# A change to a kernel

A Trainium2 kernel in raw Bass. Each change is traced through the code before it is run; then its result is given, and at the end why.

## The inputs

From the reference program:

~~~python
kernel_name = 'mk_seq_preln_d4_jaxref_r8_244b53'
~~~

The reference program's inputs, by name, type and shape:

~~~text
L0_attn_x: float32 [1, 2048, 128]
L0_attn_W_Q: float32 [16, 64, 128]
L0_attn_b_Q: float32 [16, 64]
L0_attn_W_K: float32 [16, 64, 128]
L0_attn_b_K: float32 [16, 64]
L0_attn_W_V: float32 [16, 64, 128]
L0_attn_b_V: float32 [16, 64]
L0_attn_W_O: float32 [16, 128, 64]
L0_attn_b_O: float32 [128]
L0_ffn_wg: float32 [128, 8]
L0_ffn_W: float32 [8, 128, 128]
L0_ffn_b: float32 [8, 128]
L1_attn_w_q: float32 [128, 1024]
L1_attn_w_k: float32 [128, 1024]
L1_attn_w_v: float32 [128, 1024]
L1_attn_w_u: float32 [1024, 128]
L1_attn_b_u: float32 [128]
L1_ffn_W_r: float32 [128, 128]
L1_ffn_W_k: float32 [128, 128]
L1_ffn_W_v: float32 [128, 128]
L1_ffn_mu_r: float32 [128]
L1_ffn_mu_k: float32 [128]
L2_attn_q_weight: float32 [128, 16, 8]
L2_attn_v_weight: float32 [128, 16, 8]
L2_attn_out_w: float32 [128, 128]
L2_attn_out_b: float32 [128]
L2_ffn_W1: float32 [512, 128]
L2_ffn_b1: float32 [512]
L2_ffn_W2: float32 [128, 512]
L2_ffn_b2: float32 [128]
L3_attn_ext_w1: float32 [5, 128, 64]
L3_attn_ext_b1: float32 [5, 64]
L3_attn_ext_w2: float32 [5, 64]
L3_attn_ext_b2: float32 [5]
L3_attn_qkv_w: float32 [128, 3072]
L3_attn_out_w: float32 [1024, 128]
L3_attn_out_b: float32 [128]
L3_attn_faw: float32 [16, 5]
L3_ffn_w1: float32 [512, 128]
L3_ffn_b1: float32 [512]
L3_ffn_w2: float32 [128, 512]
L3_ffn_b2: float32 [128]
~~~

## The kernel

This version passes the check below. Parts that the changes do not touch are left out, as marked.

~~~python
from contextlib import ExitStack
import numpy as np
import concourse.bass as bass
from concourse import mybir
F32 = mybir.dt.float32
F32R = mybir.dt.float32r
BF16 = mybir.dt.bfloat16
ALU = mybir.AluOpType
ACT = mybir.ActivationFunctionType
AX = mybir.AxisListType
P = 128
T = 2048
D = 128
NT = T // P
CH = 512
NC = T // CH
TPC = CH // P
HEADS, DH = 16, 64
PAIRS = HEADS // 2
QUADS = PAIRS // 2
E_EXP = 8
CAP = T // E_EXP
FF = 512
NJ = FF // P
# ... lines 25 to 31 left out
NF, FH = 5, 64
ROW_M, ROW_B, ROW_R, ROW_C = 0, 2, 4, 11
MAXB, OUT, MISC = 4, 6, 7
RING = 8
def at_least(engine, sem, value):
    if not (isinstance(value, int) and value <= 0):
# ... lines 38 to 45 stand in the diff
        for i in range(1, QUADS - 1):
            stage(i, 0, (True, True, True), main=True, prep=True, tail=True)
            stage(i, 1, (True, True, True), main=True, prep=True, tail=True)
    else:
        with fori(1, QUADS - 1) as i:
            stage(i, 0, (True, True, True), main=True, prep=True, tail=True)
            stage(i, 1, (True, True, True), main=True, prep=True, tail=True)
    stage(QUADS - 1, 0, (True, True, True), main=True, prep=True, tail=True)
    stage(QUADS - 1, 1, (True, True, True), main=True, prep=False, tail=True)
class Layer:
    def __init__(self, n, causal, scale, biased, featured):
        self.n, self.causal, self.scale = n, causal, scale
        self.biased, self.featured = biased, featured
        self.loads = 2 if biased else 1
        self.rows = 4 if featured else 0
        self.steps = []
        for c in range(NC):
            for j in range(0, TPC * (c + 1) if causal else NT, 2):
                two = [(jj, max(jj - TPC * c, 0) * P if causal else 0, causal and jj >= TPC * c) for jj in (j, j + 1)]
# ... lines 65 to 69 left out
        for k, (c, two) in enumerate(self.steps):
# ... lines 71 to 79 left out
        self.base = 0 if causal else 1
        self.units = []
        if featured:
            self.units.append([("tile0",)])
# ... lines 84 to 97 left out
        self.U = len(self.units)
        self.relus_to, self.tops_to = [0], [0]
        for u in self.units:
            plain = u[0][0] == "tile0"
            self.relus_to.append(self.relus_to[-1] + (0 if plain else 1))
            self.tops_to.append(self.tops_to[-1] + (1 if plain else 2 * len(u)))
        self.NR, self.NTOP = self.relus_to[-1], self.tops_to[-1]
        last_at = 8 if causal else 20
        full = [u for u in range(self.U) if self.units[u][0][0] != "tile0"]
        self.unit_at = {u: last_at - (len(full) - 1 - n_) for n_, u in enumerate(full)}
        if featured:
            self.unit_at[0] = self.unit_at[1]
        if causal:
            self.qk = [("Q", 0), ("K", 0), ("Q", 1), ("K", 1), ("K", 2), ("Q", 2), ("Q", 3), ("K", 3)]
            qk_at, v_at = (0, 1, 5, 6, 11, 12, 16, 18), (5, 6, 11, 12)
            mt_at, den_at, v_slot, wait = (-5, -3, 3, 10), (4, 8, 14, 21), 1, 3
        else:
            self.qk = [("K", 0), ("K", 1), ("K", 2), ("K", 3), ("Q", 0), ("Q", 1), ("Q", 2), ("Q", 3)]
            qk_at, v_at = (0, 1, 3, 4, 5, 8, 9, 11), (12, 13, 16, 17)
            mt_at, den_at, v_slot, wait = (-2, 6, 14, 22), (10, 18, 26, 34), 0, 4
        op_at = [k + wait + 1 for k in den_at]
        self.jobs = [(k - self.K, 0, kind, c) for k, (kind, c) in zip(qk_at, self.qk)]
        self.jobs += [(k - self.K, v_slot, "V", c) for c, k in enumerate(v_at)]
# ... lines 121 to 126 stand in the diff
    def here(self, items, k, main, prep, tail):
        found = []
        for item in items:
            for rel, on in ((0, main), (1, prep), (-1, tail)):
                if on and item[0] == k - rel * self.K:
                    found.append((item[1], rel, *item[2:]))
        return sorted(found, key=lambda f: f[0])
# ... lines 134 to 139 stand in the diff
            if found:
                return found[-1]
        return None
    def qk_index(self, kind, c):
        return self.qk.index((kind, c))
    def qk_needed(self, t):
        last = t // TPC if self.causal else NC - 1
        return max([self.qk_index("Q", t // TPC)] + [self.qk_index("K", c) for c in range(last + 1)]) + 1
    def chunk_units(self, c):
        return max(u for u, segs in enumerate(self.units) for g in segs
                   if g[0] == "seg" and g[1] // TPC == c and g[6]) + 1
    def k_needed(self, t):
# ... lines 152 to 157 stand in the diff
            return ctx.enter_context(nc.sbuf_tensor(name, shape, dt))
        def sem(name):
            return ctx.enter_context(nc.semaphore(name))
        x = sb("x", [P, NT, D])
        yT = sb("yT", [P, T + 2])
        Qh = [sb(f"Qh_{p}", [P, T], F32R) for p in range(2)]
        Ql = [sb(f"Ql_{p}", [P, T], F32R) for p in range(2)]
        Kh = [sb(f"Kh_{p}", [P, T], F32R) for p in range(2)]
        Kl = [sb(f"Kl_{p}", [P, T], F32R) for p in range(2)]
        Kd = [sb(f"Kd_{p}", [P, T // 2], F32R) for p in range(2)]
        V = [sb(f"V_{p}", [P, NT, P]) for p in range(2)]
        auxQ = [sb(f"auxQ_{p}", [P, T], BF16) for p in range(2)]
        auxK = sb("auxK", [P, T], BF16)
        work = sb("work", [P, 2 * RING, CH])
# ... lines 172 to 178 stand in the diff
        oN = sb("oN", [P, CH])
        den = sb("den", [P, CH])
        dcomp = sb("dcomp", [16, CH // 8])
        rcomp = sb("rcomp", [16, CH // 8])
        rden = sb("rden", [P, CH])
        wqk = [sb(f"wqk_{p}", [P, 2 * P]) for p in range(2)]
        wv = [sb(f"wv_{p}", [P, P]) for p in range(2)]
        wo = [sb(f"wo_{p}", [P, D]) for p in range(2)]
        bqk = sb("bqk", [P, 2, 2])
        bvT = sb("bvT", [P, PAIRS])
        ident = sb("ident", [P, P])
        masks = sb("masks", [P, 6, P], BF16)
        negb = sb("negb", [P, CH], BF16)
        selq = sb("selq", [P, P], BF16)
        mk0 = sb("mk0", [P, P], BF16)
        before = sb("before", [P, P])
# ... lines 195 to 230 left out
        wo_all = work[:, 12:14, :].rearrange("p a (u d) -> p (a u) d", d=D)
        bv_all = work[:, 14:16, :].rearrange("p a (u d) -> p (a u) d", d=P)
        masks_in = work[:, 0:2, :].rearrange("p a q -> p (a q)")
# ... lines 234 to 239 stand in the diff
        dve_step = sem("dve_step")
        consts_ready = sem("consts_ready")
        bv_ready = sem("bv_ready")
# ... lines 243 to 246 left out
        yt_ready = sem("yt_ready")
# ... lines 248 to 279 left out
        A[2]["bias_in"] = sem("bias_in")
        aux_ready = sem("aux_ready")
        aux_in = sem("aux_in")
        cleared, masks_ready = sem("cleared"), sem("masks_ready")
# ... lines 284 to 319 left out
        def _(sp):
# ... lines 321 to 324 left out
            def attention(L):
                s = A[L.n]
                K = L.K
                def load_pair(h, p):
                    sp.dma_start(wqk[p][:], a[f"wqk_{L.n}"][:, bass.ds(h * 2 * P, 2 * P)]).then_inc(s["wqk_in"], 16)
                    if L.biased:
                        sp.dma_start(bqk[:, p, :], a["L0_bqk"][bass.ds(h * P, P), :]).then_inc(s["wqk_in"], 16)
                    sp.dma_start(wv[p][:], a[f"wv_{L.n}"][:, bass.ds(h * P, P)]).then_inc(s["wv_in"], 16)
                def load_out(h, p):
                    sp.dma_start(wo[p][:], a[wouts[L.n]][bass.ds(h * P, P), :]).then_inc(s["wo_in"], 16)
                def load_bias(h, p):
                    for h2 in range(2):
                        sp.dma_start(bT[p][h2 * TPC:(h2 + 1) * TPC, :, :],
                                     brow_dram[bass.ds(2 * h + h2, 1), :].rearrange("o (c r q) -> (o r) c q", c=NC, r=TPC))\
                            .then_inc(s["bias_in"], 16)
                        sp.dma_start(auxQ[p][h2 * DH + ROW_B:h2 * DH + ROW_B + 2, :],
                                     bparts_dram[bass.ds(2 * h + h2, 1), :, :].rearrange("o m t -> (o m) t"))\
                            .then_inc(s["bias_in"], 16)
                def max_rows(h, c, p):
                    sp.wait_ge(s["mt_ready"], NC * h + c + 1)
                    at_least(sp, s["mrow_done"], 64 * (NC * h + c))
                    for h2 in range(2):
                        for m in range(2):
                            row = h2 * DH + ROW_M + m
                            sp.dma_start(auxQ[p][row:row + 1, c * CH:(c + 1) * CH].rearrange("o (r q) -> o r q", q=P),
                                         mrow[h2 * TPC:(h2 + 1) * TPC, c % 2, m, :]).then_inc(s["mrow_done"], 16)
                def sums_out(h, c):
                    sp.wait_ge(s["den_ready"], NC * h + c + 1)
                    for h2 in range(2):
                        sp.dma_start(dcomp[h2 * 8:(h2 + 1) * 8, :],
                                     den[h2 * DH:h2 * DH + 1, :].rearrange("o (r q) -> o r q", r=8)).then_inc(s["comp_in"], 16)
                def inverse_in(h, c):
                    sp.wait_ge(s["inv_ready"], NC * h + c + 1)
                    sp.dma_start(rden_dram.rearrange("h (r q) -> (h r) q", r=8), rcomp[:]).then_inc(s["inv_out"], 16)
                    sp.wait_ge(s["inv_out"], 16 * (NC * h + c + 1))
                    for h2 in range(2):
                        sp.dma_start(rden[head(h2), :], rden_dram[h2:h2 + 1, :].to_broadcast([DH, CH])).then_inc(s["rden_in"], 16)
                def stage(i, p, prev, main, prep, tail):
                    n = 2 * i + p
                    par = {0: p, 1: 1 - p, -1: 1 - p}
                    loads_next = n + 2 < PAIRS
                    for k in range(K):
                        if k == 0:
                            if main and loads_next:
                                sp.wait_ge(s["wqk_in"], 16 * L.loads * (n + 2))
                                sp.wait_ge(s["wv_in"], 16 * (n + 2))
                                if L.causal:
                                    sp.wait_ge(s["lo_ready"], 8 * n + 8)
# ... lines 373 to 380 stand in the diff
                        if k == 8 and main and prep:
                            at_least(sp, s["op_ready"], NC * n)
                            load_out(n + 1, 1 - p)
                        for _, rel, kind, c in L.here(L.jobs, k, main, prep, tail):
                            if kind == "mt":
                                max_rows(n + rel, c, par[rel])
                            elif kind == "den":
                                sums_out(n + rel, c)
# ... lines 389 to 399 stand in the diff
            sp.wait_ge(A[0]["x_added"], NC * PAIRS)
            attention(LAYERS[1])
            sp.wait_ge(A[1]["x_added"], NC * PAIRS)
            sp.wait_ge(F[0]["f_psum"], NC)
            sp.dma_start(work[:, 8:8 + NC, :].rearrange("p c q -> p (c q)"), a["c_aux"]).then_inc(aux_in, 16)
            for c in range(NC):
                sp.wait_ge(br_ready, c + 1)
                sp.dma_start(brow_dram[:, c * CH:(c + 1) * CH], brow).then_inc(br_out, 16)
                sp.wait_ge(bp_ready, 2 * c + 2)
                sp.dma_start(bparts_dram[:, :, c * CH:(c + 1) * CH], bparts).then_inc(br_out, 16)
            sp.wait_ge(br_out, 32 * NC)
            sp.wait_ge(aux_ready, 1)
            attention(LAYERS[2])
            sp.wait_ge(F[1]["f_used"], NC)
            sp.dma_start(out.rearrange("b (t p) d -> p (b t) d", p=P), x[:]).then_inc(out_done, 16)
            sp.wait_ge(out_done, 16)
        @block.tensor
        def _(pe):
            def layernorm(k):
                for t in range(NT):
                    pe.wait_ge(yn_ready, k * NT + t + 1)
                    mm = pe.transpose(ps[:, t // TPC, (t % TPC) * P:(t % TPC + 1) * P],
                                      work[:, t // TPC, (t % TPC) * P:(t % TPC + 1) * P], ident[:])
                    if t % TPC == TPC - 1:
                        mm.then_inc(yt_psum, 1)
            def attention(L):
                s = A[L.n]
                K, U = L.K, L.U
                def mm(o, w, m, start, stop):
                    return pe.matmul(o, w, m, start=start, stop=stop, skip_group_check=True)
                def released(kind, h, c):
                    if kind in ("Q", "K"):
                        pe.wait_ge(s["lo_ready"], 8 * h + L.qk_index(kind, c) + 1)
                    elif kind == "V":
                        pe.wait_ge(s["v_ready"], NC * h + c + 1)
                    elif kind == "mt":
                        pe.wait_ge(s["mv_ready"], 2 * NC * h + 2 * c + 1)
                    elif kind == "den":
# ... lines 438 to 461 stand in the diff
                            ins = mm(ps[head(h2), MISC, :], ones[:, 0:DH], acc[:, c % 2, h2, :], True, True)
                        ins.then_inc(s["den_psum"], 1)
                    else:
                        if c == 0:
# ... lines 466 to 473 stand in the diff
                    j, q0, diag = tiles[two]
                    at_least(pe, s["p_ready"], 2 * K * n + 2 * k - 1 + two)
                    keys = slice(j * P, (j + 1) * P)
# ... lines 477 to 482 left out
                    if diag:
                        for m in range(2):
                            for h2 in range(2):
# ... lines 486 to 501 stand in the diff
                        odd = L.causal and ends and t % 2 == 0
                        w = (nb - 1 if odd else nb) * P
                        if w:
# ... lines 505 to 542 stand in the diff
                    c, tiles = L.steps[k]
                    if k == L.first[c]:
                        at_least(pe, s["o_ready"], NC * n + c)
# ... lines 546 to 552 left out
                def stage(i, p, prev, main, prep, tail):
# ... lines 554 to 559 left out
                    def jobs(k, slot):
# ... lines 561 to 566 left out
                    for k in range(K):
                        units = L.unit_here(k, main, prep)
# ... lines 569 to 577 left out
                        for u, rel in units:
                            if L.units[u][0][0] == "tile0":
                                if L.featured:
                                    pe.wait_ge(s["bias_in"], 64 * (n + rel) + 64)
# ... lines 582 to 585 left out
                            if L.units[u][0][0] != "tile0":
# ... lines 587 to 590 left out
                        elif tail and k == 0:
                            values(n - 1, 1 - p, K - 1)
                        jobs(k, 1)
# ... lines 594 to 600 stand in the diff
                released(kind, last, c)
                job("den", last, NC - 1, 1)
                released("den", last, NC - 1)
                job("op", last, NC - 1, 1)
            def experts():
                pe.wait_ge(yt_ready, 2 * NC)
                pe.wait_ge(const_in, 16 * N_CONST)
                for t in range(NT):
                    mm = pe.matmul(ps[:, 0, t * E_EXP:(t + 1) * E_EXP], yv[:, t * P:(t + 1) * P], wg[:],
                                   start=True, stop=True)
                mm.then_inc(lg_ready, 1)
# ... lines 612 to 616 left out
                for t in range(NT):
                    pe.transpose(ps[0:E_EXP, 3 + t % 2, 0:P], small[:, 5, t, :], ident[:]).then_inc(cT_psum, 1)
# ... lines 619 to 621 left out
            def expert_tile(t):
                if t >= 2:
                    pe.wait_ge(x_exp, E_EXP * (t - 2) + E_EXP)
                b0 = 6 if t % 2 == 0 else 0
# ... lines 626 to 630 left out
            def channel_mix():
                for c in range(NC):
# ... lines 633 to 636 left out
                    for t in range(TPC):
                        mm = pe.matmul(ps[:, c % 2, t * P:(t + 1) * P],
# ... lines 639 to 645 left out
            def mix_out(c):
                pe.wait_ge(k_ready, c + 1)
                for t in range(TPC):
                    mm = pe.matmul(ps[:, 4 + c, t * P:(t + 1) * P], work[:, 4 + c, t * P:(t + 1) * P], wmix[:, 2, :],
                                   start=True, stop=True)
                mm.then_inc(mo_psum, 1)
            def l2_attention():
# ... lines 653 to 658 left out
                for c in range(NC):
                    pe.wait_ge(yt_ready, 4 * NC + c + 1)
                    for t in range(TPC):
                        mm = pe.matmul(ps[:, c, t * P:(t + 1) * P], yv[:, (c * TPC + t) * P:(c * TPC + t + 1) * P],
# ... lines 663 to 679 left out
            def mlp_out(n, c):
                s = F[n]
                pe.wait_ge(s["h_ready"], NJ * (c + 1))
                for t in range(TPC):
                    for j in range(NJ):
                        mm = pe.matmul(ps[:, 4 + c, t * P:(t + 1) * P], work[:, j * 4 + c, t * P:(t + 1) * P],
                                       wm[:, 2 * n + 1, j * P:(j + 1) * P], start=(j == 0), stop=(j == NJ - 1))
                mm.then_inc(s["f_psum"], 1)
            def weights():
# ... lines 689 to 691 left out
                for m in range(2):
                    for j in range(NJ):
                        mm = pe.transpose(ps[:, 1 + m, j * P:(j + 1) * P], work[:, 4 + m, j * P:(j + 1) * P], ident[:])
                    mm.then_inc(wT_psum, 1)
                pe.wait_ge(bv_ready, 1)
                for u in range(PAIRS):
                    mm = pe.matmul(ps[:, 7, 0:D], bv_all[:, u, :], wo_all[:, u, :], start=(u == 0), stop=(u == PAIRS - 1))
                mm.then_inc(gam_psum, 1)
            def features():
# ... lines 701 to 703 left out
                for c in range(NC):
                    for m in range(3):
                        M = P if m < 2 else FH
# ... lines 707 to 711 left out
                    for m in range(3):
                        M = P if m < 2 else FH
                        mm = pe.matmul(ps[0:NF, 3, :], w2b[0:M, m, :], work[0:M, m, :], start=(m == 0), stop=(m == 2))
                    mm.then_inc(ft_psum, 1)
# ... lines 716 to 720 left out
            pe.wait_ge(const_in, 16 * N_CONST)
            pe.wait_ge(consts_ready, 1)
            weights()
# ... lines 724 to 736 stand in the diff
            layernorm(4)
            l2_attention()
            layernorm(5)
# ... lines 740 to 747 left out
        def _(act):
            def layernorm(k):
                act.wait_ge(var_ready, k + 1)
                act.activation(sd[:], stats[:, :, 0], ACT.Sqrt).then_inc(sd_ready, 1)
                for c in range(NC):
                    act.wait_ge(yt_psum, k * NC + c + 1)
                    act.activation(yv[:, c * CH:(c + 1) * CH], bank(c), ACT.Copy).then_inc(yt_ready, 1)
            def attention(L):
                s = A[L.n]
                K, U = L.K, L.U
                def copy_out(h, c):
                    act.wait_ge(s["pv_done"], K * h + L.end[c])
                    at_least(act, s["on_ready"], NC * h + c - 1)
                    act.activation(oT[:, c % 2, :], bank(OUT), ACT.Copy).then_inc(s["o_ready"], 1)
                def sums(h, c):
# ... lines 763 to 777 stand in the diff
                def stage(i, p, prev, main, prep, tail):
                    n = 2 * i + p
                    par = {0: p, 1: 1 - p, -1: 1 - p}
                    for k in range(K):
                        jobs = L.here(L.jobs, k, main, prep, tail)
                        if main:
                            for two in range(2):
                                q0 = L.steps[k][1][two][1]
                                e = (2 * k + two) % RING
                                act.wait_ge(s["st_ready"], 2 * K * n + 2 * k + two + 1)
                                back = k - RING // 2
                                summed = L.sums_to[back + 1] if back >= 0 else L.sums_to[K + back + 1] - L.NS
                                at_least(act, s["acc_ready"], L.NS * n + summed)
                                at_least(act, s["pv_done"], K * n + back + 1)
                                act.activation(work[:, 2 * e:2 * e + 2, q0:CH], ps[:, 2 * two:2 * two + 2, q0:CH], ACT.Exp,
                                               scale=L.scale).then_inc(s["p_ready"], 1)
                        for sl, rel, kind, c in jobs:
                            if sl == 0:
                                job(kind, n + rel, c, par[rel])
                        for u, rel in L.unit_here(k, main, prep):
                            if L.units[u][0][0] != "tile0":
                                h = n + rel
                                w = L.units[u][-1][2] + L.units[u][-1][4] * P
                                act.wait_ge(s["md_ready"], L.NR * h + L.relus_to[u] + 1)
                                act.activation(over[:, :, 0:w], ps[:, MAXB:MAXB + 2, 0:w], ACT.Relu).then_inc(s["relu_ready"], 1)
                        for sl, rel, kind, c in jobs:
                            if sl == 1:
# ... lines 805 to 811 stand in the diff
            attention(LAYERS[0])
            layernorm(1)
# ... lines 814 to 823 left out
            for c in range(NC):
                act.wait_ge(r_psum, c + 1)
                act.activation(work[:, 8 + c, :], bank(c % 2), ACT.Sigmoid).then_inc(r_ready, 1)
                act.wait_ge(k_psum, c + 1)
                act.activation(work[:, 12 + c, :], bank(2 + c % 2), ACT.Relu).then_inc(kr_ready, 1)
# ... lines 829 to 837 left out
            for c in range(NC):
                for m in range(3):
                    M = P if m < 2 else FH
# ... lines 841 to 843 left out
                    act.activation(work[0:M, m, :], ps[0:M, m, :], ACT.Gelu, bias=bext[0:M, m:m + 1]).then_inc(ft_ready, 1)
# ... lines 845 to 853 left out
            for m in range(NC * NJ):
                act.wait_ge(F[1]["h_psum"], m + 1)
                c, j = m // NJ, m % NJ
                act.activation(work[:, j * 4 + c, :], bank(m % 4), ACT.Gelu, bias=b1[:, 1, j:j + 1]).then_inc(F[1]["h_ready"], 1)
        @block.gpsimd
        def _(pool):
            for p in range(2):
                pool.memset(auxQ[p][:], 0.0)
# ... lines 862 to 867 stand in the diff
                pool.memset(auxK[h2 * DH:h2 * DH + ROW_R, :], 1.0)
                pool.memset(negb[h2 * DH:h2 * DH + 1, :], -BIG)
                pool.memset(selq[h2 * DH:h2 * DH + 1, 0:NREG], 1.0).then_inc(cleared, 1)
            pool.wait_ge(cleared, 3)
        @block.vector
        def _(dve):
# ... lines 874 to 893 left out
                    dve.wait_ge(yn_ready, (k + 1) * NT)
                    link(dve.tensor_tensor(x[:], x[:], obias[:, bias:bias + 1, :].to_broadcast([P, NT, D]), ALU.add))
# ... lines 896 to 915 stand in the diff
                            dve.scalar_tensor_tensor(mval[:], top, -1.0, bT[p][:, c, :], ALU.mult, ALU.subtract)\
                                .then_inc(s["mv_ready"], 1)
                        else:
                            dve.tensor_scalar(mval[:], top, -1.0, None, ALU.mult).then_inc(s["mv_ready"], 1)
# ... lines 920 to 932 left out
                def normalise(h, c):
# ... lines 934 to 936 left out
                    dve.tensor_tensor(oN[:], oT[:, c % 2, :], rden[:], ALU.mult).then_inc(s["on_ready"], 1)
                def add(n, k):
                    c, tiles = L.steps[k]
                    slots = [2 * ((2 * k + two) % RING) for two in range(2)]
                    done = L.NS * n + L.sums_to[k]
                    for m, op in enumerate(L.sums[k]):
                        if op[0] == "pair":
# ... lines 944 to 946 left out
                            dve.tensor_tensor(acc[:, c % 2, :, q0:CH], work[:, slots[0]:slots[0] + 2, q0:CH],
                                              work[:, slots[1]:slots[1] + 2, q0:CH], ALU.add).then_inc(s["acc_ready"], 1)
# ... lines 949 to 951 left out
                        else:
                            _, two, q0 = op
                            o = acc[:, c % 2, :, q0:CH]
# ... lines 955 to 965 stand in the diff
                    for _, t, col, b, nb, begins, ends in L.units[u]:
                        w = nb * P
                        for h2 in range(2):
                            start = LOWEST if begins else mpart[:, 1, h2, t:t + 1]
                            if L.featured and t == 0 and begins:
# ... lines 971 to 977 stand in the diff
                    par = {0: p, 1: 1 - p, -1: 1 - p}
                    for k in range(K):
                        jobs = L.here(L.jobs, k, main, prep, tail)
                        units = L.unit_here(k, main, prep)
                        for u, rel in units:
                            if L.units[u][0][0] == "tile0":
                                tops(n + rel, u)
                        if main:
                            add(n, k)
                        for sl, rel, kind, c in jobs:
                            if sl == 0:
                                job(kind, n + rel, c, par[rel])
                        for _, rel, kind, c in L.here(L.later, k, main, prep, tail):
                            if kind == "inv":
                                inverse(n + rel, c)
                            else:
                                normalise(n + rel, c)
                        for sl, rel, kind, c in jobs:
                            if sl == 1:
                                job(kind, n + rel, c, par[rel])
# ... lines 998 to 1004 stand in the diff
                dve.wait_ge(s["x_added"], NC * PAIRS)
            def abs_sum(o, w):
                return dve.tensor_reduce(o, w, AX.X, ALU.add, apply_absolute_value=True)
# ... lines 1008 to 1155 left out
            dve.tensor_copy(masks[:].rearrange("p m q -> p (m q)"), masks_in[:, 0:6 * P]).then_inc(masks_ready, 1)
            dve.wait_ge(masks_ready, 1)
            dve.tensor_scalar(mu[:, 2:4], mu[:, 0:2], -1.0, 1.0, ALU.mult, ALU.add)
# ... lines 1159 to 1164 stand in the diff
            experts()
            link(dve.memset(bqk[:], 0.0))
            layernorm(2, bias=1)
# ... lines 1168 to 1226 left out
    tiles = lambda w: w.reshape(NJ, P, D).transpose(1, 0, 2).reshape(P, FF)
# ... lines 1228 to 1250 left out
~~~

## The check

Each version is built for the chip and then run in the instruction-level simulator with its race detector on. The run must end, and the outputs must be finite and agree with the reference within bounds. A version can fail by a data race, a semaphore race, a deadlock, NaN or inf, wrong values, a read of memory that it has not written, or a refusal by the build. The simulator fills memory that was never written with NaN and refuses most reads of bytes that still belong to an earlier tile. The race detector takes semaphore waits and drains, with what follows from them, as order. Queue order serves between TensorE's matmuls and transposes, except in the row-tile case below; on another engine it does not order a compute instruction's write after an earlier compute instruction's read, whatever the distance. It also counts as data races, when nothing orders them, two engines on one PSUM bank and 32-partition quadrant, reads included; two matmuls from different row tiles of one tiling mode into one bank and quadrant; and two Pool instructions in which different Q7 cores both read or both write the same 16 partitions, the cores being counted from each operand's start partition. A wait on an engine's compute instruction covers its earlier compute instructions. Most reads of SBUF or PSUM bytes last written under another tensor's name are refused, padding included.

## Change 1, to the kernel above

~~~diff
--- before.py
+++ after.py
@@ -38,8 +38,8 @@
         engine.wait_ge(sem, value)
 def head(h2):
     return slice(h2 * DH, (h2 + 1) * DH)
-def each_stage(fori, stage):
-    stage(-1, 1, (False, False, False), main=False, prep=True, tail=False)
+def each_stage(fori, opening, stage):
+    opening()
     stage(0, 0, (False, True, False), main=True, prep=True, tail=False)
     stage(0, 1, (True, True, False), main=True, prep=True, tail=True)
     if fori is None:
@@ -121,6 +121,25 @@
         self.jobs += [(k, 0, "mt", c) for c, k in enumerate(mt_at)]
         self.jobs += [(k, 0, "den", c) for c, k in enumerate(den_at)]
         self.jobs += [(k, 0, "op", c) for c, k in enumerate(op_at)]
+        early = [u for u in range(self.U) if self.unit_at[u] < 0]
+        mts = [c for c, k in enumerate(mt_at) if k < 0]
+        self.opening, units = [], list(early)
+        ahead = 2 if causal else 5
+        others = self.qk[ahead:] + [("V", c) for c in range(NC)]
+        for kind, c in self.qk[:ahead]:
+            self.opening.append(("job", kind, c))
+        if featured:
+            self.opening.append(("unit", units.pop(0)))
+        while units or others or mts:
+            while mts and (not units or units[0] >= self.chunk_units(mts[0])):
+                self.opening.append(("job", "mt", mts.pop(0)))
+            ready = not others or all(self.qk_needed(g[1]) <= 8 - sum(o[0] != "V" for o in others)
+                                      for u in units[:1] for g in self.units[u])
+            if units and ready:
+                self.opening.append(("unit", units.pop(0)))
+            if others:
+                self.opening.append(("job", *others.pop(0)))
+        self.n_open = len(early)
         self.later = [(k + 1, 1, "inv", c) for c, k in enumerate(den_at)]
         self.later += [(k + wait, 1, "mul", c) for c, k in enumerate(den_at)]
         self.copies = [(k, 2, "out", c) for c, k in enumerate(self.end)]
@@ -134,6 +153,15 @@
     def unit_here(self, k, main, prep):
         return [(u, rel) for u in range(self.U) for rel, on in ((0, main), (1, prep))
                 if on and self.unit_at[u] == k - rel * self.K]
+    def opening_items(self):
+        jobs, units = 0, 0
+        for item in self.opening:
+            if item[0] == "job":
+                yield (*item, jobs % 4)
+                jobs += 1
+            else:
+                yield (*item, None, MAXB + 2 * (units % 2))
+                units += 1
     def last_job(self, main, prep, tail):
         for k in reversed(range(self.K)):
             found = self.here(self.jobs, k, main, prep, tail)
@@ -152,6 +180,7 @@
         return (t // TPC if self.causal else NC - 1) + 1
 LAYERS = [Layer(0, False, 0.125, True, False), Layer(1, True, 1.0 / 64, False, False),
           Layer(2, False, 0.125, False, True)]
+LN_OF = [0, 2, 6]
 def program(nc, a, out):
     with ExitStack() as ctx:
         def sb(name, shape, dt=F32):
@@ -172,7 +201,7 @@
         acc = sb("acc", [P, 2, 2, CH])
         over = sb("over", [P, 2, CH])
         mpart = sb("mpart", [P, 2, 2, NT])
-        mcol = sb("mcol", [P, NC, 2 * TPC])
+        mcol = sb("mcol", [P, NC, DH])
         mval = sb("mval", [2 * TPC, P])
         mrow = sb("mrow", [2 * TPC, 2, 2, P], BF16)
         oT = sb("oT", [P, 2, CH])
@@ -234,6 +263,8 @@
         ps = ctx.enter_context(nc.psum_tensor("ps", [P, 8, CH], F32))
         def bank(b):
             return ps[:, b, :]
+        def excess_of(b):
+            return over if b == MAXB else work[:, 2 * RING - 2:2 * RING, :]
         yv = yT[:, 1:T + 1]
         const_in = sem("const_in")
         x_in = sem("x_in")
@@ -373,8 +404,6 @@
                                 else:
                                     sp.wait_ge(s["v_ready"], NC * n + NC)
                                 load_pair(n + 2, p)
-                            if not main:
-                                load_out(n + 1, 1 - p)
                         if k == 1 and prep and L.featured:
                             at_least(sp, s["st_ready"], 2 * K * n)
                             load_bias(n + 1, 1 - p)
@@ -389,11 +418,18 @@
                         for _, rel, kind, c in L.here(L.later, k, main, prep, tail):
                             if kind == "inv":
                                 inverse_in(n + rel, c)
-                load_pair(0, 0)
-                sp.wait_ge(s["wqk_in"], 16 * L.loads)
-                sp.wait_ge(s["wv_in"], 16)
-                load_pair(1, 1)
-                each_stage(None, stage)
+                def opening():
+                    load_pair(0, 0)
+                    load_out(0, 0)
+                    if L.featured:
+                        load_bias(0, 0)
+                    sp.wait_ge(s["wqk_in"], 16 * L.loads)
+                    sp.wait_ge(s["wv_in"], 16)
+                    load_pair(1, 1)
+                    for what, kind, c, b in L.opening_items():
+                        if what == "job" and kind == "mt":
+                            max_rows(0, c, 0)
+                each_stage(None, opening, stage)
                 sums_out(PAIRS - 1, NC - 1)
                 inverse_in(PAIRS - 1, NC - 1)
             attention(LAYERS[0])
@@ -438,24 +474,26 @@
                         pe.wait_ge(s["den_ready"], NC * h + c + 1)
                     else:
                         pe.wait_ge(s["x_added"], NC * h + c + 1)
-                def job(kind, h, c, p):
+                def job(kind, h, c, p, b=MISC):
                     if kind in ("Q", "K"):
                         if (kind, c) == L.qk[0]:
                             pe.wait_ge(s["wqk_in"], 16 * L.loads * h + 16 * L.loads)
-                        cols = slice(0, P) if kind == "Q" else slice(P, 2 * P)
-                        pe.matmul(bank(MISC), wqk[p][:, cols], yv[:, c * CH:(c + 1) * CH],
-                                  start=True, stop=True).then_inc(s["proj_ready"], 1)
+                        w = 0 if kind == "Q" else P
+                        for h2 in range(2):
+                            ins = mm(ps[head(h2), b, :], wqk[p][:, w + h2 * DH:w + (h2 + 1) * DH],
+                                     yv[:, c * CH:(c + 1) * CH], True, True)
+                        ins.then_inc(s["proj_ready"], 1)
                     elif kind == "V":
                         if c == 0:
                             pe.wait_ge(s["wv_in"], 16 * h + 16)
                         for t in range(TPC):
-                            ins = pe.matmul(ps[:, MISC, t * P:(t + 1) * P],
-                                            yv[:, (c * TPC + t) * P:(c * TPC + t + 1) * P], wv[p][:],
-                                            start=True, stop=True)
+                            for h2 in range(2):
+                                k0 = (c * TPC + t) * P + h2 * DH
+                                ins = mm(ps[head(h2), b, t * P:(t + 1) * P], yv[:, k0:k0 + DH], wv[p][:], True, True)
                         ins.then_inc(s["v_psum"], 1)
                     elif kind == "mt":
                         pe.wait_ge(s["top_ready"], L.NTOP * h + L.tops_to[L.chunk_units(c)])
-                        pe.transpose(ps[0:2 * TPC, MISC, 0:P], mcol[:, c, :], ident[:]).then_inc(s["mt_psum"], 1)
+                        mm(ps[0:DH, b, 0:P], mcol[:, c, :], ident[:], True, True).then_inc(s["mt_psum"], 1)
                     elif kind == "den":
                         pe.wait_ge(s["acc_ready"], L.NS * h + L.sums_to[L.end[c]])
                         for h2 in range(2):
@@ -466,8 +504,9 @@
                             pe.wait_ge(s["wo_in"], 16 * h + 16)
                         pe.wait_ge(s["on_ready"], NC * h + c + 1)
                         for t in range(TPC):
-                            ins = pe.matmul(ps[:, MISC, t * P:(t + 1) * P], oN[:, t * P:(t + 1) * P], wo[p][:],
-                                            start=True, stop=True)
+                            for h2 in range(2):
+                                k0 = t * P + h2 * DH
+                                ins = mm(ps[head(h2), MISC, t * P:(t + 1) * P], oN[:, k0:k0 + DH], wo[p][:], True, True)
                         ins.then_inc(s["op_ready"], 1)
                 def scores(n, p, k, two):
                     c, tiles = L.steps[k]
@@ -486,16 +525,16 @@
                                 ins = mm(ps[:, 2 * two + h2, q0:q0 + P], masks[head(h2), m, :], masks[head(h2), 2 + m, :],
                                          False, m == 1)
                     ins.then_inc(s["st_ready"], 1)
-                def tile0(h, p):
+                def tile0(h, p, b0=MAXB):
                     pe.wait_ge(s["hi_ready"], 8 * h + L.qk_needed(0))
                     at_least(pe, s["top_ready"], L.NTOP * h)
                     for h2 in range(2):
-                        mm(ps[:, MAXB + h2, 0:P], Qh[p][head(h2), 0:P], Kh[p][head(h2), 0:P], True, False)
+                        mm(ps[:, b0 + h2, 0:P], Qh[p][head(h2), 0:P], Kh[p][head(h2), 0:P], True, False)
                     for h2 in range(2):
-                        ins = mm(ps[:, MAXB + h2, 0:P], auxQ[p][head(h2), 0:P], mk0[head(h2), :], False, True)
+                        ins = mm(ps[:, b0 + h2, 0:P], auxQ[p][head(h2), 0:P], mk0[head(h2), :], False, True)
                     ins.then_inc(s["mb_ready"], 1)
-                def excess(h, p, u):
-                    at_least(pe, s["top_ready"], L.NTOP * h + L.tops_to[u])
+                def excess(h, p, u, b0=MAXB, back=0):
+                    at_least(pe, s["top_ready"], L.NTOP * h + L.tops_to[max(u - back, 0)])
                     for _, t, col, b, nb, _, ends in L.units[u]:
                         pe.wait_ge(s["hi_ready"], 8 * h + L.qk_needed(t))
                         pe.wait_ge(s["kd_ready"], NC * h + L.k_needed(t))
@@ -505,38 +544,38 @@
                             masked = L.featured and b == 0
                             diag = L.causal and ends and not odd
                             for h2 in range(2):
-                                ins = mm(ps[:, MAXB + h2, col:col + w], Qh[p][head(h2), t * P:(t + 1) * P],
+                                ins = mm(ps[:, b0 + h2, col:col + w], Qh[p][head(h2), t * P:(t + 1) * P],
                                          Kd[p][head(h2), b * P:b * P + w], True, not (masked or diag or odd))
                             if masked:
                                 for h2 in range(2):
-                                    ins = mm(ps[:, MAXB + h2, col:col + P], auxQ[p][head(h2), t * P:(t + 1) * P],
+                                    ins = mm(ps[:, b0 + h2, col:col + P], auxQ[p][head(h2), t * P:(t + 1) * P],
                                              mk0[head(h2), :], False, True)
                             if diag:
                                 for m in range(2):
                                     for h2 in range(2):
-                                        ins = mm(ps[:, MAXB + h2, col + w - P:col + w], masks[head(h2), m, :],
+                                        ins = mm(ps[:, b0 + h2, col + w - P:col + w], masks[head(h2), m, :],
                                                  masks[head(h2), 4 + m, :], False, m == 1)
                         if odd:
                             for h2 in range(2):
-                                ins = mm(ps[:, MAXB + h2, col + w:col + w + P], auxK[head(h2), 0:P], negb[head(h2), 0:P],
+                                ins = mm(ps[:, b0 + h2, col + w:col + w + P], auxK[head(h2), 0:P], negb[head(h2), 0:P],
                                          w == 0, True)
                     ins.then_inc(s["md_ready"], 1)
-                def base(h, p, u):
+                def base(h, p, u, b0=MAXB):
                     pe.wait_ge(s["relu_ready"], L.NR * h + L.relus_to[u] + 1)
                     for _, t, col, b, nb, _, ends in L.units[u]:
                         odd = L.causal and ends and t % 2 == 0
                         masked = L.featured and t == 0
                         tiles = Kh[p][:].rearrange("p (b two k) -> p b two k", two=2, k=P)
                         for h2 in range(2):
-                            ins = mm(ps[:, MAXB + h2, col:col + nb * P], Qh[p][head(h2), t * P:(t + 1) * P],
+                            ins = mm(ps[:, b0 + h2, col:col + nb * P], Qh[p][head(h2), t * P:(t + 1) * P],
                                      tiles[head(h2), b:b + nb, L.base, :], True, not (masked or odd))
                         if masked:
                             for h2 in range(2):
-                                ins = mm(ps[:, MAXB + h2, col:col + nb * P], selq[head(h2), :], negb[head(h2), 0:nb * P], False, True)
+                                ins = mm(ps[:, b0 + h2, col:col + nb * P], selq[head(h2), :], negb[head(h2), 0:nb * P], False, True)
                         if odd:
                             for m in range(2):
                                 for h2 in range(2):
-                                    ins = mm(ps[:, MAXB + h2, col + (nb - 1) * P:col + nb * P], masks[head(h2), m, :],
+                                    ins = mm(ps[:, b0 + h2, col + (nb - 1) * P:col + nb * P], masks[head(h2), m, :],
                                              masks[head(h2), 4 + m, :], False, m == 1)
                     ins.then_inc(s["mb_ready"], 1)
                 def values(n, p, k):
@@ -594,7 +633,29 @@
                         for u, rel in units:
                             if L.units[u][0][0] != "tile0":
                                 base(n + rel, par[rel], u)
-                each_stage(pe.Fori, stage)
+                def opening():
+                    based = None
+                    for what, kind, c, b in L.opening_items():
+                        if what == "job":
+                            if kind != "mt":
+                                pe.wait_ge(yt_ready, NC * LN_OF[L.n] + c + 1)
+                            if job_at[b] is not None:
+                                released(*job_at[b])
+                            job(kind, 0, c, 0, b)
+                            job_at[b] = (kind, 0, c)
+                        elif L.units[kind][0][0] == "tile0":
+                            pe.wait_ge(s["bias_in"], 64)
+                            tile0(0, 0, b)
+                        else:
+                            excess(0, 0, kind, b, 1)
+                        if based is not None:
+                            base(0, 0, *based)
+                        based = (kind, b) if what == "unit" and L.units[kind][0][0] != "tile0" else None
+                    if based is not None:
+                        base(0, 0, *based)
+                    pe.wait_ge(s["v_ready"], NC)
+                job_at = [None] * 4
+                each_stage(pe.Fori, opening, stage)
                 last = PAIRS - 1
                 values(last, 1, K - 1)
                 _, _, kind, c = L.last_job(True, False, True)
@@ -724,13 +785,11 @@
             layernorm(0)
             pe.wait_ge(cleared, 3)
             pe.wait_ge(masks_ready, 1)
-            pe.wait_ge(yt_ready, NC)
             attention(LAYERS[0])
             layernorm(1)
             pe.wait_ge(yt_ready, 2 * NC)
             experts()
             layernorm(2)
-            pe.wait_ge(yt_ready, 3 * NC)
             attention(LAYERS[1])
             layernorm(3)
             channel_mix()
@@ -763,15 +822,15 @@
                     act.wait_ge(s["den_psum"], NC * h + c + 1)
                     at_least(act, s["comp_in"], 32 * (NC * h + c))
                     act.activation(den[:], bank(MISC), ACT.Copy).then_inc(s["den_ready"], 1)
-                def job(kind, h, c, p):
+                def job(kind, h, c, p, b=MISC):
                     if kind in ("Q", "K"):
                         act.wait_ge(s["proj_ready"], 8 * h + L.qk_index(kind, c) + 1)
                         dst, w = (Qh, 0) if kind == "Q" else (Kh, 1)
-                        act.activation(dst[p][:, c * CH:(c + 1) * CH], bank(MISC), ACT.Identity,
+                        act.activation(dst[p][:, c * CH:(c + 1) * CH], bank(b), ACT.Identity,
                                        bias=bqk[:, p, w:w + 1]).then_inc(s["hi_ready"], 1)
                     elif kind == "V":
                         act.wait_ge(s["v_psum"], NC * h + c + 1)
-                        act.activation(V[p][:, c * TPC:(c + 1) * TPC, :].rearrange("p t d -> p (t d)"), bank(MISC),
+                        act.activation(V[p][:, c * TPC:(c + 1) * TPC, :].rearrange("p t d -> p (t d)"), bank(b),
                                        ACT.Copy).then_inc(s["v_ready"], 1)
                     elif kind == "den":
                         sums(h, c)
@@ -805,7 +864,15 @@
                                 job(kind, n + rel, c, par[rel])
                         for _, rel, _, c in L.here(L.copies, k, main, prep, tail):
                             copy_out(n + rel, c)
-                each_stage(act.Fori, stage)
+                def opening():
+                    for what, kind, c, b in L.opening_items():
+                        if what == "job":
+                            job(kind, 0, c, 0, b)
+                        elif L.units[kind][0][0] != "tile0":
+                            w = L.units[kind][-1][2] + L.units[kind][-1][4] * P
+                            act.wait_ge(s["md_ready"], L.relus_to[kind] + 1)
+                            act.activation(excess_of(b)[:, :, 0:w], ps[:, b:b + 2, 0:w], ACT.Relu).then_inc(s["relu_ready"], 1)
+                each_stage(act.Fori, opening, stage)
                 copy_out(PAIRS - 1, NC - 1)
                 sums(PAIRS - 1, NC - 1)
             layernorm(0)
@@ -862,6 +929,7 @@
             pool.memset(auxK[:], 0.0)
             pool.memset(negb[:], 0.0)
             pool.memset(selq[:], 0.0)
+            pool.memset(mcol[:], 0.0)
             pool.memset(mk0[:], 0.0).then_inc(cleared, 1)
             pool.wait_ge(cleared, 1)
             for h2 in range(2):
@@ -896,20 +964,20 @@
             def attention(L):
                 s = A[L.n]
                 K, U = L.K, L.U
-                def job(kind, h, c, p):
+                def job(kind, h, c, p, b=MISC):
                     cols = slice(c * CH, (c + 1) * CH)
                     if kind in ("Q", "K"):
                         dve.wait_ge(s["hi_ready"], 8 * h + L.qk_index(kind, c) + 1)
                         hi, lo, w = (Qh[p], Ql[p], 0) if kind == "Q" else (Kh[p], Kl[p], 1)
-                        dve.scalar_tensor_tensor(lo[:, cols], bank(MISC), bqk[:, p, w:w + 1], hi[:, cols].bitcast(F32),
+                        dve.scalar_tensor_tensor(lo[:, cols], bank(b), bqk[:, p, w:w + 1], hi[:, cols].bitcast(F32),
                                                  ALU.add, ALU.subtract).then_inc(s["lo_ready"], 1)
                         if kind == "K":
-                            tiles = Kh[p][:].bitcast(F32).rearrange("p (b two k) -> p b two k", two=2, k=P)
-                            dve.tensor_tensor(Kd[p][:, c * (CH // 2):(c + 1) * (CH // 2)].rearrange("p (b k) -> p b k", k=P),
+                            tiles = Kh[p][:].bitcast(F32).rearrange("p (n two k) -> p n two k", two=2, k=P)
+                            dve.tensor_tensor(Kd[p][:, c * (CH // 2):(c + 1) * (CH // 2)].rearrange("p (n k) -> p n k", k=P),
                                               tiles[:, 2 * c:2 * c + 2, 1 - L.base, :], tiles[:, 2 * c:2 * c + 2, L.base, :],
                                               ALU.subtract).then_inc(s["kd_ready"], 1)
                     elif kind == "mt":
-                        top = ps[0:2 * TPC, MISC, 0:P]
+                        top = ps[0:2 * TPC, b, 0:P]
                         dve.wait_ge(s["mt_psum"], NC * h + c + 1)
                         if L.featured:
                             dve.wait_ge(s["bias_in"], 64 * h + 64)
@@ -955,11 +1023,12 @@
                             dve.wait_ge(s["p_ready"], 2 * K * n + 2 * k + two + 1)
                             dve.wait_ge(s["acc_ready"], done + m)
                             dve.tensor_tensor(o, o, work[:, slots[two]:slots[two] + 2, q0:CH], ALU.add).then_inc(s["acc_ready"], 1)
-                def tops(h, u):
+                def tops(h, u, b0=MAXB):
                     based = U * h + u + 1
+                    clipped = excess_of(b0)
                     if L.units[u][0][0] == "tile0":
                         dve.wait_ge(s["mb_ready"], based)
-                        dve.tensor_reduce(mpart[:, 0, :, 0], ps[:, MAXB:MAXB + 2, 0:P], AX.X, ALU.max).then_inc(s["top_ready"], 1)
+                        dve.tensor_reduce(mpart[:, 0, :, 0], ps[:, b0:b0 + 2, 0:P], AX.X, ALU.max).then_inc(s["top_ready"], 1)
                         return
                     at_least(dve, s["top_ready"], L.NTOP * h + L.tops_to[u])
                     dve.wait_ge(s["mb_ready"], based)
@@ -971,7 +1040,7 @@
                                 start = mpart[:, 0, h2, t:t + 1]
                             to = h2 * TPC + t % TPC
                             dst = mcol[:, t // TPC, to:to + 1] if ends else mpart[:, 1, h2, t:t + 1]
-                            dve.tensor_tensor_reduce(over[:, h2, col:col + w], ps[:, MAXB + h2, col:col + w], over[:, h2, col:col + w],
+                            dve.tensor_tensor_reduce(clipped[:, h2, col:col + w], ps[:, b0 + h2, col:col + w], clipped[:, h2, col:col + w],
                                                      1.0, start, ALU.add, ALU.max, dst).then_inc(s["top_ready"], 1)
                 def stage(i, p, prev, main, prep, tail):
                     n = 2 * i + p
@@ -998,7 +1067,13 @@
                         for u, rel in units:
                             if L.units[u][0][0] != "tile0":
                                 tops(n + rel, u)
-                each_stage(None, stage)
+                def opening():
+                    for what, kind, c, b in L.opening_items():
+                        if what == "job":
+                            job(kind, 0, c, 0, b)
+                        else:
+                            tops(0, kind, b)
+                each_stage(None, opening, stage)
                 inverse(PAIRS - 1, NC - 1)
                 normalise(PAIRS - 1, NC - 1)
                 job("op", PAIRS - 1, NC - 1, 1)
@@ -1159,6 +1234,7 @@
             for m in range(3):
                 dve.tensor_scalar(w2b[:, m, :], w2m[:, m, :], w2ext[:, m:m + 1], None, ALU.mult)
             dve.wait_ge(x_in, 16)
+            dve.wait_ge(cleared, 3)
             layernorm(0, bias=0)
             attention(LAYERS[0])
             layernorm(1)
~~~

### Trace

1. Hunks in order.
- `each_stage` takes `opening`, replacing `stage(-1, 1, ...)`.
- `Layer` builds `self.opening`; `ahead` is 2 if causal, else 5.
- `opening_items` gives jobs PSUM bank `jobs % 4` (0..3) and units banks 4/5 or 6/7.
- `LN_OF = [0, 2, 6]` is added.
- `mcol` grows from 8 to 64 columns per chunk.
- `excess_of(b)` is `over` or `work[:, 14:16, :]`.
- SP: `load_out` leaves `if not main`; `opening` loads the weights and runs `max_rows`.
- PE: Q, K, V and op become two 64-column matmuls each; mt becomes a matmul into `ps[0:64, b]`; units take `b0` and `back`; `opening` waits on `yt_ready` per chunk; the waits `yt_ready, NC` and `yt_ready, 3 * NC` go.
- ACT and DVE get bank arguments and openings; two rearrange letters become `n`.
- Pool clears `mcol`; DVE waits `cleared` 3 before `layernorm(0)`.

2. Are the split matmuls legal, and are the row tiles safe? Q: lhsT `wqk[p][:, w + h2*64 ...]` is [128,64], rhs is [128,512], out is 64 partitions x 512 fp32, exactly one 2 KiB bank. All 128 rows are used, and the outputs start at partitions 0 and 64, so these are column tiles in different quadrants. The Trainium skill's PSUM page makes the zero region bank x quadrants written, so the second `start=True` does not clear the first one's bits. V writes disjoint columns with nothing accumulating. These forms close.

3. mt: `mm(ps[0:DH, b, 0:P], mcol[:, c, :], ident[:], True, True)` reads 64 columns, of which DVE writes only 8. The remaining 56 come from `pool.memset(mcol[:], 0.0)`, placed before the `mk0` memset that increments `cleared`. PE waits `cleared, 3` and DVE does as well, so there is neither a NaN nor an unordered first write. Growth is 4*56*4 = 896 bytes per partition; the total cannot be formed from the printed lines.

4. Layer 0 opening (not causal). K = 4*8 = 32 steps. The unit lines are left out; 16 tiles of 8 blocks at 4 blocks per unit suggest 32 units, the first at 20-31 = -11, so 11 early. `mts = [0]`. Jobs are K0 K1 K2 K3 Q0, then Q1 Q2 Q3 V0..V3 beside units 0..6, then mt0 before unit 8. Banks: K0..K3 in 0..3, Q0 in 0, Q1..Q3 in 1..3, V0..V3 in 0..3, mt0 in 0.

5. Can the first scores into bank 0 overtake the DVE read of mt0? `pe.wait_ge(s["v_ready"], NC)` does not cover it. But unit 10's `excess` waits for `tops_to[9]`, which needs DVE's `tops(0, 8)`, issued after mt0's DVE read. A wait on an engine's compute instruction covers its earlier compute instructions, so the order holds.

6. Reuse of the unit buffers: with `back=1`, unit u waits for the tops of all units through u-2, the last user of the same bank pair. The ACT relu of unit u follows `md_ready`, hence the same wait, so overwriting `over` or `work[:, 14:16]` is ordered too. `bv_all` shares slots 14:16, but its PE read comes earlier on PE than the matmul that increments `md_ready`. Nothing is found here.

7. Layer 0 against the layernorm's banks. PE's layernorm transposes chunk c into bank c, and ACT reads it: `act.activation(yv[...], bank(c), ACT.Copy).then_inc(yt_ready, 1)`. The old `pe.wait_ge(yt_ready, NC)` covered all four reads. Now PE waits `NC * LN_OF[L.n] + c + 1`. K0..K3 land in banks 0..3 with waits 1, 2, 3, 4, so chunk and bank agree. Q0 then follows the wait of 4. Layer 0 is ordered, and layer 2 has the same job order.

8. Layer 1 is causal, so `ahead = 2` and `qk` begins Q0, K0, Q1, K1. The first two items are:
- Q0: bank 0, wait `yt_ready >= 4*2+0+1 = 9`. ACT has read bank 0, which is fine.
- K0: bank 1, wait `yt_ready >= 9` again. ACT's read of bank 1 is the copy that raises `yt_ready` to 10.

9. Does anything else order K0 after the read of bank 1? `if job_at[b] is not None` is false for bank 1. In `job`, `if (kind, c) == L.qk[0]` matches only Q0, and its wait is for `wqk_in`, a DMA count. SP's `load_pair(0, 0)` in this attention waits for no layernorm copy. The program hunk shows `layernorm(2)` followed directly by `attention(LAYERS[1])`, with `pe.wait_ge(yt_ready, 3 * NC)` removed. No PE unit stands between the two jobs, because both come from `self.qk[:ahead]`.

So the K0 matmuls write `ps[0:64, 1, :]` and `ps[64:128, 1, :]` while ACT may still be reading `bank(1)` for chunk 1 of yT. Both touch bank 1 in all four quadrants. TensorE queue order says nothing about ACT. If PE goes first, chunk 1 of yT would also hold projection values. The PSUM page calls such a pair a collision, and the bytes conflict as well.

10. The later layer 1 jobs: Q1 in bank 2 waits for 10, yet bank 2's ACT read gives 11. Before Q1, the unit's `excess` waits for `hi_ready` of Q0 and K0. Those are ACT instructions issued after all of ACT's layernorm copies, so Q1 onward is ordered. With mt0 and mt1 inside, the V jobs are the last four and cover all four banks, so the hand-over to the scores holds. The hole is K0 alone.

11. The rest: `load_out(0, 0)` now precedes the waits, but the previous attention's `x_added` wait on SP covers the old `wo` reads. On ACT and DVE the opening visits the same items in the same order as PE, and no cyclic wait shows. The rearrange letters avoid the new argument `b` and change nothing in shape.

12. Weighing: the only fault found is K0's write to bank 1 in layer 1, ordered after only the first of the four layernorm copies. It needs no special schedule for a detector that works from waits, since no chain of waits exists. No earlier deadlock, refusal or unwritten read was found. The forecast is a data race on PSUM bank 1 between PE and ACT.

Verdict before the run: it fails with a data race (chance of passing: 5 in 100).

### Result

The version deadlocked.

~~~text
DeadlockException: Deadlock detected!
simulate(): machine quiescent with 32 timeline(s) still parked — deadlock:
  core 0 I-1833: parked on SemWait { wait: SyncWait { sync_type: semaphore, id: 123, ant_name: Some("top_ready_0"), wait_mode: sem_ge_imm, wait_value: Some(16), wait_reg: None }, receive_overhead_ns: 29 }
  core 0 I-23799: parked on SemWait { wait: SyncWait { sync_type: semaphore, id: 120, ant_name: Some("md_ready_0"), wait_mode: sem_ge_imm, wait_value: Some(9), wait_reg: None }, receive_overhead_ns: 8 }
[cut]
~~~

## Trying a fix

In layer 0 `top_ready_0` 16 is `tops_to[8]`, likely units 0 to 7 at two tops each. That wait is PE's mt0. `md_ready_0` 9 is ACT's relu of unit 8, queued on PE behind mt0. The opening list puts mt0 directly behind unit 7, but PE holds `base(0, 0, *based)` back until the next item has been issued. So mt0 waits for `tops(0, 7)`, which waits for `mb_ready` 8 from the base behind mt0. The new `based` delay set it off. An mt item must issue the pending base first; doing so on PE keeps the item order of all engines. The cut lines are not needed for this. Separately, layer 1's K0 takes bank 1 after `yt_ready` 9, while ACT's read raises it to 10; `max(c, b)` covers data and bank.

~~~diff
--- before.py
+++ after.py
@@ -639,5 +639,8 @@
                         if what == "job":
                             if kind != "mt":
-                                pe.wait_ge(yt_ready, NC * LN_OF[L.n] + c + 1)
+                                pe.wait_ge(yt_ready, NC * LN_OF[L.n] + max(c, b) + 1)
+                            elif based is not None:
+                                base(0, 0, *based)
+                                based = None
                             if job_at[b] is not None:
                                 released(*job_at[b])
~~~

The base of unit 7 now needs only `relu_ready` 8, whose excess is already issued, so its tops and mt0 can finish. Clearing `based` prevents a second base. K0 in layer 1 waits for 10, and every `yt_ready` count is reached without PE's attention. The deadlock hid everything later; the main risk is layer 2, where the opening now takes banks 0 to 3 right after left-out feature code, and the untotalled memory already passed the build. Chance of passing: 77 in 100.

The patched version failed with a data race.

~~~text
RaceCondition: Single-core race (core 0)
WRITE(wv_0) without proper synchronization with prior op READ(wv_0) which is PE instruction #7175, but this WRITE is only synchronized with PE instructions through #7127. The current op is SDMA packets on HWDGE queue of SP (qSPDynamicHW) engines 0,1,2,3,4,5,6,7,8,9,10,11,12,13,14,15 (#363 on engine 0).
Prior Instruction I-9468 :  PE Matmult out=[dt.float32@ps_set+262528:[[4096, 64], [1, 128]]] in=[dt.float32@wv_0_set:[[128, 128], [1, 128]], dt.float32@yT_set+1473:[[2050, 128], [1, 64]]] start_tensor_calc=True stop_tensor_calc=True tile_size=(128, 64) tile_position=(0, 64)  update:S[v_psum_1]++1
[cut]
~~~

### A second try, on top of the first

The first fault is gone: layer 0 ran past its opening, and a second fault that the deadlock hid now shows in layer 1. `v_psum_1` marks a V matmul; its yT offset 1473 is 1 + 11*128 + 64, so it is the last one of chunk 2. The write on SP's queue is `load_pair(2, 0)` at `k == 0` of stage 0. A causal layer waits there for `lo_ready` 8 only. In a stage that suffices, since K3 at 18 follows V at 5, 6, 11 and 12. The new opening takes `self.qk` first and V last, so `lo_ready` 8 does not cover the V jobs, #7175 among them. SP must wait for V as well. `v_ready` at `NC * n + NC` does it, and `lo_ready` stays for the Q and K reads. The non-causal branch already waits for V.

~~~diff
--- before.py
+++ after.py
@@ -402,6 +402,5 @@
                                 if L.causal:
                                     sp.wait_ge(s["lo_ready"], 8 * n + 8)
-                                else:
-                                    sp.wait_ge(s["v_ready"], NC * n + NC)
+                                sp.wait_ge(s["v_ready"], NC * n + NC)
                                 load_pair(n + 2, p)
                         if k == 1 and prep and L.featured:
~~~

ACT raises `v_ready` to 4 only after `v_psum` 4, so all four V jobs have read `wv_0` before the reload. For later pairs the count is reached in the preceding stage, so SP gains no cyclic wait, and layers 0 and 2 keep theirs. What remains is what this race hid: the rest of layer 1, and layer 2's opening in banks 0 to 3 after left-out feature code. The latter is likely covered by the waits before it. Chance of passing: 80 in 100.

The patched version passed the check.

The check now passes, which bears out the base before mt0 and the `v_ready` wait. No run tested `max(c, b)` alone, and the patched version was not run on a chip. The patch cures the faults. It gives up the delayed `base` in front of an mt item and lets K0 of layer 1 start one layernorm copy later. SP also holds layer 1's first reload of `wv[0]` until ACT has copied all four V chunks. The change otherwise stands, and the printed lines show no further place to mend.

## Why change 1 failed

A wait must not precede, on its own in-order queue, the work that has to satisfy it; this follows from PE's call order in `opening()`. Before the change, unit 7 was likely at k = -4, and its `base` was issued in that step, before mt 0 at -2. A chip would hang as well.

The second rule: a DMA that refills a buffer has to be ordered after its last reader, directly or through other waits, and a count that stands in for that reader holds only while the job order does.

The trace in hindsight. Step 4 wrote "mt0 before unit 8" and went no further. It never set PE's deferred `base` of unit 7 beside the `mt` job's wait for `tops_to[L.chunk_units(c)]`. Expanding PE's calls as V3, base 6, excess 7, mt 0, base 7 would have shown 14 tops done against the 16 awaited.

Step 5 assumed that `tops(0, 8)` is reached. Step 11 compared only the item order across engines and closed with "no cyclic wait shows", although PE's real order differs from the item order. Step 12's "No earlier deadlock" rested on that.

The race in steps 8 and 9 is a separate fault by the code. The deadlock in layer 0 came first, and no run reported this race, since the first try already closed it together with the deadlock. The patched version does not have it: `max(c, b) + 1` makes K0 of layer 1 wait for 10.

Step 12's "only fault" also passed over SP's `load_pair(n + 2, p)`. Step 10 had placed layer 1's V jobs last but did not set that order beside the wait in front of the reload of `wv[0]`. The second run showed that SP's other waits did not cover those reads either.

To carry over. When a software-pipelined loop defers part of one item until after the next, write out the engine's actual call order. For every wait inside the next item, check that its count does not include the deferred part. When a change reorders jobs, check again each wait that uses one job's count to stand for another's.
